# A change to a kernel

A Trainium2 kernel in raw Bass. Each change is traced through the code before it is run; then its result is given, and at the end why.

## The inputs

From the reference program:

~~~python
kernel_name = 'mk_seq_postln_d1_jaxref_r4_af8b33'
~~~

The reference program's inputs, by name, type and shape:

~~~text
L0_attn_x: float32 [8, 1024, 256]
L0_attn_Wq1: float32 [256, 256]
L0_attn_Wq2: float32 [256, 256]
L0_attn_Wk1: float32 [256, 256]
L0_attn_Wk2: float32 [256, 256]
L0_attn_Wv: float32 [512, 256]
L0_attn_Wc: float32 [256, 512]
L0_attn_gn_w: float32 [32]
L0_attn_gn_b: float32 [32]
L0_attn_gamma: float32 [32]
L0_attn_lq1: float32 [16, 1, 1]
L0_attn_lk1: float32 [16, 1, 1]
L0_attn_lq2: float32 [16, 1, 1]
L0_attn_lk2: float32 [16, 1, 1]
L0_ffn_wqkv: float32 [2, 256, 1536]
L0_ffn_q_scale: float32 [2, 64]
L0_ffn_k_scale: float32 [2, 64]
L0_ffn_wo: float32 [2, 512, 256]
L0_ffn_ln_g: float32 [2, 256]
L0_ffn_ln_b: float32 [2, 256]
L0_ffn_w1: float32 [2, 256, 1364]
L0_ffn_b1: float32 [2, 1364]
L0_ffn_w2: float32 [2, 682, 256]
L0_ffn_b2: float32 [2, 256]
~~~

## The kernel

This version passes the check below. Parts that the changes do not touch are left out, as marked.

~~~python
import math
from contextlib import ExitStack
import concourse.bass as bass
from concourse import mybir
F32 = mybir.dt.float32
F32R = mybir.dt.float32r
BF16 = mybir.dt.bfloat16
ALU = mybir.AluOpType
ACT = mybir.ActivationFunctionType
AX_X = mybir.AxisListType.X
P = 128
EPS = 1e-5
# ... lines 13 to 16 left out
VC = 2 * HS
# ... lines 18 to 24 left out
LAYERS = 2
LHEADS = 8
LD = 64
WIN = 8
HID = 682
HB = 6
HLAST = HID - (HB - 1) * P
HPAIR = 64 + HLAST
NORM_SHIFT = 10
def done(n):
    return n + START
def sent(n):
    return 16 * n + START
# ... lines 38 to 78 left out
def fbank(m, use):
    return 2 if (m + use) % 2 else 7
V_USE = (0, 5, 12, 18)
def score_cols(hp, n):
    return slice(hp % 2 * 256, hp % 2 * 256 + n)
# ... lines 84 to 88 left out
def program(nc, d, nb):
    assert nb % 2 == 0
    with ExitStack() as ctx:
        top = [nc.sbuf_base]
        places = {}
        def sb(name, shape, dt):
            n = 2 if dt == BF16 else 4
            for x in shape[1:]:
                n *= x
            at = (top[0] + 31) // 32 * 32
            top[0] = at + n
            places[name] = at
            return nc.alloc_sbuf_tensor_at(name, shape, dt, offset=at)
        def low_of(tile, name, shape):
            return nc.alloc_sbuf_tensor_at(name, shape, F32R, offset=places[tile])
        def over(tile, name, shape):
            return nc.alloc_sbuf_tensor_at(name, shape, F32, offset=places[tile])
        def sem(name):
            s = ctx.enter_context(nc.semaphore(name))
            counters.append(s)
            return s
        counters = []
        ps = ctx.enter_context(nc.psum_tensor("ps", [P, 8, 512], F32))
# ... lines 112 to 163 left out
        wql = low_of("wqkv0", "wql", [P, 2, 1536])
# ... lines 165 to 184 left out
        ptw = sb("ptw", [P, 4, 4, P], F32)
        oth = sb("oth", [P, 4, 512], F32R)
        otl = sb("otl", [P, 4, 512], F32R)
        cn = sb("cn", [P, 2, 512], F32)
        sqf = sb("sqf", [P, 2, 512], F32)
        cnl = low_of("cn", "cnl", [P, 2, 512])
        cnh = low_of("sqf", "cnh", [P, 2, 512])
        both = sb("both", [P, 2, 512], F32)
        assert top[0] <= base_late, top[0]
        top[0] = base_late
        wo = sb("wo", [P, 4, 256], F32)
        wol = low_of("wo", "wol", [P, 4, 256])
        woh = sb("woh", [P, 4, 256], F32R)
        xh = sb("xh", [P, 2, 2, P], F32R)
        xl = sb("xl", [P, 2, 2, P], F32R)
        w1 = sb("w1", [P, 2, 2 * HB - 1, P], F32)
# ... lines 201 to 213 stand in the diff
        sqx = sb("sqx", [P, 2, 512], F32)
        wqkv = [wqkv0, over("xf", "wqkv1", [P, 2, 1536])]
        assert places["sqx"] + 4096 == places["xf"] + 12288
        rlx = sb("rlx", [P, 512], F32)
        assert top[0] <= nc.sbuf_top, top[0]
        const_ready = sem("const_ready")
        w_ready = sem("w_ready")
        x_ready = [sem(f"x_ready{i}") for i in range(4)]
        ident_ready = sem("ident_ready")
        lam_ready = sem("lam_ready")
        proj_full = sem("proj_full")
        high_done = sem("high_done")
        rest_done = sem("rest_done")
        mid_done = sem("mid_done")
        low_done = sem("low_done")
        v_done = sem("v_done")
# ... lines 230 to 270 left out
        w2_ready = sem("w2_ready")
# ... lines 272 to 308 left out
        ssum_done = sem("ssum_done")
        fm_full = sem("fm_full")
        fc_done = sem("fc_done")
        fs_done = sem("fs_done")
        fv_full = sem("fv_full")
        fl_done = sem("fl_done")
        fr_done = sem("fr_done")
        fn_done = sem("fn_done")
        ch_done = sem("ch_done")
        cl_done = sem("cl_done")
        bw_full = sem("bw_full")
        b1_done = sem("b1_done")
        w1h_done = sem("w1h_done")
        w1l_done = sem("w1l_done")
        g_full = sem("g_full")
        gv_done = sem("gv_done")
        a_full = sem("a_full")
# ... lines 326 to 331 stand in the diff
        xf_sum = sem("xf_sum")
        xfc_sum = sem("xfc_sum")
        lm_full = sem("lm_full")
        lc_done = sem("lc_done")
        lq_done = sem("lq_done")
        lqc_sum = sem("lqc_sum")
        lvar_full = sem("lvar_full")
        ll_done = sem("ll_done")
        lr_done = sem("lr_done")
        last_done = sem("last_done")
        storedf = sem("storedf")
        TENSORS_A = 6
        ALL = nb * HEADS
        SLOTS_ALL = AHEAD + (ALL - 2) * SLOTS + 1
        ITER = nb * LAYERS
        LAST = ITER * WIN
        FIRST = 2 * nb * (LAYERS - 1)
# ... lines 349 to 351 left out
        def _(sp):
# ... lines 353 to 358 left out
            def load_x(b):
                for half in range(2):
                    if b >= 2:
                        sp.wait_ge(z_done, done((b - 2) * 4 + 2 * half + 2))
                    cols = slice(half * 512, half * 512 + 512)
                    sp.dma_start(xt[:, b % 2, :, cols], d["x"][b, :, :, cols].rearrange("c p t -> p c t")).then_inc(x_ready[b % 2 * 2 + half], 16)
            def store_x(b):
                for half in range(2):
                    cols = slice(half * 512, half * 512 + 512)
                    sp.wait_ge(norm_done, done(b * 2 + half + 1))
                    sp.dma_start(d["sx"][b, :, :, cols].rearrange("c p t -> p c t"), z[:, :, cols]).then_inc(stored[half], 16)
# ... lines 370 to 385 left out
            def values_out(g):
# ... lines 387 to 392 left out
                rows = slice(VC * (h % 4), VC * (h % 4 + 1))
                sp.dma_start(ya[rows, h // 4, :], wy[64:96, h % 2, :]).then_inc(y_ready[h % 2], 16)
                sp.dma_start(yb[rows, :], wy[96:128, h % 2, :]).then_inc(y_ready[h % 2], 16)
# ... lines 396 to 399 left out
            def load(lb, half):
# ... lines 401 to 403 left out
                if lb >= nb:
                    sp.wait_ge(storedb[half], sent(lb - nb + 1))
                sp.dma_start(xs[:, :, 1 + half * 512:513 + half * 512],
                             d["sx"][lb, :, :, half * 512:half * 512 + 512].rearrange("c p t -> p c t")).then_inc(xs_ready[half], 16)
            def load_second_phase():
                for u in range(UNROLL):
                    sp.wait_ge(op_ready[u], sent(12 * ALL // UNROLL))
                for half in range(2):
                    sp.wait_ge(stored[half], sent(1))
# ... lines 413 to 440 left out
            for half in range(2):
                sp.wait_ge(stored[half], sent(nb))
            def load_first(m):
                n = m - FIRST
                b, half = divmod(n, 2)
                if n:
                    sp.wait_ge(storedf, sent(n))
# ... lines 448 to 472 left out
            fill(b1, "b1", 0, b1_ready)
            fill(w2, "w2", 0, w2_ready)
# ... lines 475 to 479 left out
            for lb in range(ITER):
# ... lines 481 to 484 left out
                if lb == nb:
# ... lines 486 to 489 left out
                    sp.wait_ge(hh_done, done(lb * 2 * HB))
                    fill(w1, "w1", 1, w1_ready)
                    fill(b1, "b1", 1, b1_ready)
                if lb:
                    hand_over(2 * lb - 1)
                if lb == nb:
                    fill(w2, "w2", 1, w2_ready)
# ... lines 497 to 504 left out
            sp.wait_ge(storedf, sent(HALVES - FIRST))
        @block.tensor
        def _(pe):
            pe.wait_ge(w_ready, sent(TENSORS_A))
# ... lines 509 to 525 left out
            def project_qk(b, k, bank, kcs):
                c, n, half = k // 8, k % 8 // 2, k % 2
                if kcs[0] == 0:
                    pe.wait_ge(x_ready[b % 2 * 2 + half], sent(b // 2 + 1))
# ... lines 530 to 534 left out
            def project_v(b, n, bank, blocks):
                j, t = n // 2, n % 2
                if blocks[0] == 0:
                    pe.wait_ge(x_ready[b % 2 * 2 + t], sent(b // 2 + 1))
# ... lines 539 to 544 left out
            def project_out(b, n, bank, fs):
                oc, half = n % 2, n // 2
                for f in fs:
                    pe.wait_ge(yn_done, done(b * 4 + f + 1))
                    mmi = in_columns(bank, 0, 512, wc[:, f, oc * P:(oc + 1) * P],
# ... lines 550 to 588 left out
            def piece(g, k, slot):
                r, c0, w, _ = PIECES[k % 12]
                u, i = g % UNROLL, k // 12
                if k == 0:
                    pe.wait_ge(op_ready[u], sent((g - u) * 3 + 12))
# ... lines 594 to 602 left out
            def scores(g, kb, i):
                u = g % UNROLL
                if kb == 0:
                    if g:
                        extra_read(g - 1, i)
                    if i == 0:
                        pe.wait_ge(mrow_ready, sent(2 * g + 2))
# ... lines 610 to 706 left out
            def tail_out(n, f):
                b, oc, half = nb - 1, n % 2, n // 2
# ... lines 709 to 715 left out
                mmi = pe.matmul(ps[:, TAIL_BANK[n], :], wc[:, f, oc * P:(oc + 1) * P],
# ... lines 717 to 732 left out
            def project(W, n, bank, kc):
                cols = slice(n * 512, n * 512 + 512)
                if kc == 0 and W % (nb * WIN) == 0:
                    pe.wait_ge(wql_done, done(W // (nb * WIN) * 3 + n + 1))
                for i, (v, w) in enumerate(((xh, wqh), (xl, wqh), (xh, wql))):
                    mmi = pe.matmul(ps[:, bank, :], v[:, W % 2, kc, :], w[:, kc, cols],
# ... lines 739 to 753 left out
            def values(W, kc):
                m, c = half_of(W), W % 4
                if kc == 0:
# ... lines 757 to 771 left out
                    if m >= 0 and c == 3:
                        pe.wait_ge(hh_done, done(m * HB + 4))
                mmi = project(W, 2, fbank(m, V_USE[c]), kc)
# ... lines 775 to 793 left out
            def scores(W, hp):
# ... lines 795 to 803 left out
                for q in range(2):
                    rows = slice(64 * q, 64 * q + 64)
                    pe.matmul(ps[:, 4 + q, score_cols(hp, n)], qp[rows, hp, :],
                              kp[rows, hp, :, :].rearrange("p a k -> p (a k)")[:, 0:n], start=True, stop=True).then_inc(s_full, 1)
# ... lines 808 to 834 left out
            def attention_out(m, oc, fs, beside):
                if m < 0:
                    for f in fs:
                        tail_out(oc, f)
                    return
                if oc == 0 and fs[0] == 0:
# ... lines 841 to 844 left out
                if oc == 1 and fs[0] == 0:
# ... lines 846 to 849 left out
                cols = slice(oc * P, (oc + 1) * P)
                for f in fs:
                    for n, (w, v) in enumerate(((woh, oth), (woh, otl), (wol, oth))):
                        mmi = pe.matmul(ps[:, fbank(m, 1 + oc), :], w[:, f, cols], v[:, f, :],
# ... lines 854 to 856 left out
            def mean(m):
# ... lines 858 to 862 left out
                pe.matmul(ps[:, fbank(m, 3), :], mean_w[:], both[:, 0, :], start=True, stop=True).then_inc(fm_full, 1)
            def variance(m):
# ... lines 865 to 869 left out
                pe.matmul(ps[:, fbank(m, 4), :], mean_w[:], both[:, 1, :], start=True, stop=True).then_inc(fv_full, 1)
# ... lines 871 to 885 left out
            def weigh_bias(l):
                pe.wait_ge(lnp_ready, sent(l + 1))
                pe.wait_ge(w1_ready, sent(l + 1))
# ... lines 889 to 893 left out
            def inner(m, out, j, cols, kc, wait):
                if wait:
                    pe.wait_ge(ch_done, done(2 * m + kc + 1))
                pe.matmul(out, w1h[:, kc, j, cols], cnh[:, kc, :], start=kc == 0, stop=False)
                pe.matmul(out, w1l[:, kc, j, cols], cnh[:, kc, :], start=False, stop=False)
                if wait:
                    pe.wait_ge(cl_done, done(2 * m + kc + 1))
                return pe.matmul(out, w1h[:, kc, j, cols], cnl[:, kc, :], start=False, stop=kc == 1)
            def gate(m, j, beside, kcs=(0, 1)):
# ... lines 903 to 920 left out
                for kc in kcs:
                    if j < HB - 1:
                        mmi = inner(m, ps[:, fbank(m, 6 + j), :], j, slice(0, P), kc, j == 0)
                    else:
                        mmi = inner(m, ps[0:HPAIR, fbank(m, 6 + j), :], 2 * HB - 2, slice(0, HPAIR), kc, False)
                if kcs[-1] == 1:
                    mmi.then_inc(g_full, 1)
            def hidden(m, j, beside, kcs=(0, 1)):
                if m < 0:
                    if j == 0:
                        for kc in kcs:
                            tail_variance(1, kc)
                    return
                if kcs[0] == 1:
                    pass
                elif j == 0:
                    pe.wait_ge(gv_done, done(m * HB + 6))
                elif j == 1:
                    if beside:
                        pe.wait_ge(vt_done, done(4 * m + 7))
                else:
                    pe.wait_ge(hh_done, done(m * HB + j - 1))
                for kc in kcs:
                    mmi = inner(m, ps[:, fbank(m, 13 + j), :], HB - 1 + j, slice(0, P), kc, False)
                if kcs[-1] == 1:
                    mmi.then_inc(a_full, 1)
            def ffn_out(m, oc, js, beside):
# ... lines 948 to 961 stand in the diff
                m, c = half_of(W), W % 4
                if c == 0:
                    queries(W + 1, 0)
                    queries(W + 1, 1)
                    scores(W, 2)
                    scores(W, 3)
                    transpose_p(W, 0)
                    keys(W + 1, 0)
                    keys(W + 1, 1)
                    values(W, 0)
                    values(W, 1)
                    if W % (nb * WIN) == 4:
                        weigh_bias(W // (nb * WIN))
                    attention_out(m, 0, (0,), True)
                    transpose_p(W, 1)
                    attention_out(m, 0, (1,), True)
                    attention_out(m, 0, (2,), True)
# ... lines 979 to 1105 left out
            for oc in range(2):
                attention_out(m, oc, range(4), False)
# ... lines 1108 to 1115 left out
            for oc in range(2):
                ffn_out(m, oc, range(HB), False)
# ... lines 1118 to 1120 left out
        def _(act):
            act.wait_ge(w_ready, sent(TENSORS_A))
# ... lines 1123 to 1126 left out
            def high(b, k, bank):
                c, n, half = k // 8, k % 8 // 2, k % 2
                if b and k % 8 == 0:
                    for u in range(UNROLL):
                        last = (b - 1) * HEADS + 8 * c + 4 + u
                        act.wait_ge(op_ready[u], sent((last - u) * 3 + 12))
                act.wait_ge(proj_full, done(b * QKV_SLOTS + (k if k < 8 else k + 8) + 1))
                act.activation(part[:, 0, n, c, half * 512:half * 512 + 512], ps[:, bank, :], ACT.Copy).then_inc(high_done, 1)
            def middle(b, k):
                c, n, half = k // 8, k % 8 // 2, k % 2
                act.wait_ge(rest_done, done(b * 16 + k + 1))
                act.activation(part[:, 1, n, c, half * 512:half * 512 + 512], rest[:, k % 2, :], ACT.Copy).then_inc(mid_done, 1)
            def keep_v(b, n, bank):
# ... lines 1140 to 1143 left out
                act.activation(va[:, group % VGROUPS, 4 * t:4 * t + 4, :],
                               ps[:, bank, :].rearrange("p (k e) -> p k e", e=P), ACT.Copy).then_inc(v_done, 1)
# ... lines 1146 to 1167 left out
            def copy_out(g, half):
# ... lines 1169 to 1171 left out
                act.activation(ev[:, half * 512:half * 512 + 512], ps[:, 4 + half, :], ACT.Copy).then_inc(ev_done, 1)
# ... lines 1173 to 1213 left out
            def split_wqkv(l, n):
                if n == 0:
                    act.wait_ge(wq_ready[l], sent(1))
                if l and n == 0:
                    act.wait_ge(qk_full, done(nb * WIN))
                if l and n == 2:
                    act.wait_ge(v_full, done(nb * WIN))
                cols = slice(n * 512, n * 512 + 512)
                act.activation(wqh[:, :, cols], wqkv[l][:, :, cols], ACT.Copy).then_inc(wqh_done, 1)
            for g in range(ALL):
# ... lines 1224 to 1228 left out
                if g == ALL - 1:
                    split_wqkv(0, 0)
# ... lines 1231 to 1236 left out
                if g == ALL - 1:
                    split_wqkv(0, 1)
# ... lines 1239 to 1241 left out
                if g == ALL - 1:
                    split_wqkv(0, 2)
# ... lines 1244 to 1265 left out
            def values(W):
                act.wait_ge(v_full, done(W + 1))
                act.wait_ge(o_full, done(W * 4))
                act.activation(vt[:, W % 2, :], ps[:, fbank(half_of(W), V_USE[W % 4]), :], ACT.Copy).then_inc(vt_done, 1)
            def place_q(W):
# ... lines 1271 to 1273 left out
                act.activation(qp[:, :, :], ps[:, 3, :].rearrange("p (a k) -> p a k", a=4), ACT.Copy).then_inc(t_read, 1)
            def place_k(W):
# ... lines 1276 to 1278 left out
                act.activation(kp[:, :, W % 2, :], ps[:, 3, :].rearrange("p (a k) -> p a k", a=4), ACT.Copy).then_inc(t_read, 1)
# ... lines 1280 to 1286 left out
            def place_p(W, hp):
# ... lines 1288 to 1290 left out
                act.activation(ptw[:, hp, :, :].rearrange("p (q a) k -> p q a k", q=2)[:, :, 0:n, :],
                               ps[:, 3, :].rearrange("p (q a k) -> p q a k", q=2, a=2)[:, :, 0:n, :],
                               ACT.Copy).then_inc(t_read, 1)
            def split_wo(l):
                act.wait_ge(wo_ready, sent(l + 1))
                act.activation(woh[:, :, :], wo[:, :, :], ACT.Copy).then_inc(woh_done, 1)
            def heads_high(W):
# ... lines 1298 to 1301 left out
                act.activation(oth[:, :, c * P:(c + 1) * P], ps[:, 6, :].rearrange("p (a q) -> p a q", a=4),
                               ACT.Copy).then_inc(oh_done, 1)
# ... lines 1304 to 1311 left out
            def inverse_deviation(m):
# ... lines 1313 to 1318 left out
                act.activation(rlf[:, :], ps[:, fbank(m, 4), :], ACT.Ln, bias=eps_c[:, 0:1]).then_inc(fl_done, 1)
                act.wait_ge(fl_done, done(m + 1))
                act.activation(rlf[:, :], rlf[:, :], ACT.Exp, scale=-0.5).then_inc(fr_done, 1)
            def inputs_high(m):
                if m < 0:
                    return
                for kc in range(2):
                    act.wait_ge(fn_done, done(2 * m + kc + 1))
                    act.activation(cnh[:, kc, :], cn[:, kc, :], ACT.Copy).then_inc(ch_done, 1)
            def split_w1(l):
                act.wait_ge(lnp_ready, sent(l + 1))
                act.wait_ge(w1_ready, sent(l + 1))
                for kc in range(2):
                    act.activation(w1h[:, kc, :, :], w1[:, kc, :, :], ACT.Copy, scale=lnp[:, 0, kc:kc + 1]).then_inc(w1h_done, 1)
            def final_squares(m):
                n = m - FIRST
                if n < 0:
                    return
                act.wait_ge(lc_done, done(n + 1))
                act.wait_ge(lqc_sum, done(n))
                act.activation(sqx[:, :, :], xf[:, :, :], ACT.Square).then_inc(lq_done, 1)
            def final_inverse(m):
                n = m - FIRST
                if n < 0:
                    return
                act.wait_ge(lvar_full, done(n + 1))
                act.wait_ge(last_done, done(n))
                act.activation(rlx[:, :], ps[:, 6, :], ACT.Ln, bias=eps_c[:, 0:1]).then_inc(ll_done, 1)
                act.wait_ge(ll_done, done(n + 1))
                act.activation(rlx[:, :], rlx[:, :], ACT.Exp, scale=-0.5).then_inc(lr_done, 1)
            def gate_out(m, j):
                if m < 0:
# ... lines 1351 to 1357 stand in the diff
                                   bias=b1[:, j:j + 1]).then_inc(gv_done, 1)
                else:
                    act.activation(gb_[0:HPAIR, j, :], ps[0:HPAIR, fbank(m, 6 + j), :], ACT.Identity,
                                   bias=b1[0:HPAIR, 2 * HB - 2:2 * HB - 1]).then_inc(gv_done, 1)
            def gelu_table(m):
                if m >= 0:
                    act.preload_act_table_set("gelu_and_others")
            def gelu(m, j):
                if m < 0:
                    return
                act.wait_ge(gv_done, done(m * HB + j + 1))
                if j < HB - 1:
# ... lines 1370 to 1375 stand in the diff
            def attend(W):
                m, c = half_of(W), W % 4
                if c == 0:
                    exps(W, 0)
                    exps(W, 1)
                    place_p(W, 0)
                    exps(W, 2)
                    exps(W, 3)
                    squares(W + 1)
                    values(W)
                    place_p(W, 1)
                    inverse_norms(W + 1)
                    place_p(W, 2)
                    place_p(W, 3)
                    if W % (nb * WIN) == 4:
                        split_w1(W // (nb * WIN))
                    place_q(W + 1)
# ... lines 1393 to 1395 left out
                elif c == 1:
# ... lines 1397 to 1399 left out
                    place_p(W, 0)
                    squares(W + 1)
                    inputs_high(m)
                    inverse_norms(W + 1)
                    values(W)
                    place_p(W, 1)
                    exps(W, 2)
                    gate_out(m, 0)
                    gate_out(m, 1)
                    exps(W, 3)
                    place_p(W, 2)
                    gate_out(m, 2)
                    place_p(W, 3)
                    gate_out(m, 3)
                    place_q(W + 1)
                    place_k(W + 1)
                    heads_high(W)
# ... lines 1417 to 1422 stand in the diff
                    exps(W, 0)
                    exps(W, 1)
                    squares(W + 1)
                    final_inverse(m - 1)
                    place_p(W, 0)
                    values(W)
                    inverse_norms(W + 1)
                    gelu_table(m)
                    gelu(m, 0)
                    gelu(m, 1)
                    gelu(m, 2)
                    gelu(m, 3)
                    gelu(m, 4)
                    gelu(m, 5)
# ... lines 1437 to 1448 stand in the diff
                    if m < 0:
                        log_variance(nb - 1, 1, TAIL_VAR[1])
                        inverse_deviation_z(nb - 1, 1)
# ... lines 1452 to 1457 stand in the diff
                    inverse_norms(W + 1)
                    values(W)
                    place_p(W, 1)
                    exps(W, 3)
                    place_p(W, 2)
                    place_p(W, 3)
                    place_q(W + 1)
                    place_k(W + 1)
                    heads_high(W)
                    if W % (nb * WIN) == 3:
                        split_wo(W // (nb * WIN))
                    if W == nb * WIN - 1:
                        split_wqkv(1, 2)
            squares(0)
            inverse_norms(0)
            over_time(nb * 4 - 1)
            place_q(0)
            place_k(0)
            for W in range(LAST):
                attend(W)
            m = half_of(LAST)
            final_squares(m - 1)
            squared_deviations(m)
            final_inverse(m - 1)
            inverse_deviation(m)
            inputs_high(m)
            for j in range(HB):
                gate_out(m, j)
            gelu_table(m)
# ... lines 1487 to 1492 stand in the diff
        def _(dve):
            dve.memset(mc[:, :, :, :], NEG).then_inc(const_ready, 1)
            dve.memset(kt[96:128, :, :, :], -1.0).then_inc(const_ready, 1)
            dve.wait_ge(w_ready, sent(TENSORS_A))
            dve.tensor_copy(ident_b[:], identf[:]).then_inc(ident_ready, 1)
            dve.tensor_tensor(lam_t[:, :, :], lam_in[:, 0:2, :], lam_in[:, 2:4, :], ALU.mult).then_inc(lam_ready, 1)
            dve.wait_ge(lam_ready, done(2))
            dve.tensor_scalar(lam_t[:, :, :], lam_t[:, :, :], 1.0, None, ALU.add).then_inc(lam_ready, 1)
            dve.wait_ge(lam_ready, done(3))
            dve.reciprocal(lam_t[:, :, :], lam_t[:, :, :]).then_inc(lam_ready, 1)
            dve.wait_ge(lam_ready, done(4))
            dve.tensor_tensor(lam_t[:, 0, :], lam_t[:, 1, :], lam_t[:, 0, :], ALU.subtract).then_inc(lam_ready, 1)
            dve.wait_ge(lam_ready, done(5))
            dve.tensor_scalar(nlam[:, :, :], lam_t[:, 0, :].unsqueeze(2).broadcast_to([P, HEADS, VC]),
                              -LAMBDA_INIT, None, ALU.add).then_inc(lam_ready, 1)
            dve.tensor_tensor(gsc[:, :], gnp[:, 0:2], gnp[:, 2:3].broadcast_to([P, 2]), ALU.mult).then_inc(lam_ready, 1)
            dve.wait_ge(lam_ready, done(7))
            dve.tensor_scalar(gsc[:, :], gsc[:, :], 1.0 - LAMBDA_INIT, None, ALU.mult).then_inc(lam_ready, 1)
            dve.wait_ge(lam_ready, done(8))
            dve.wait_ge(const_ready, done(8))
            def residual(b, k, bank):
# ... lines 1514 to 1519 left out
                dve.tensor_tensor(rest[:, k % 2, :], ps[:, bank, :], part[:, 0, n, c, half * 512:half * 512 + 512],
                                  ALU.subtract).then_inc(rest_done, 1)
            def add_x(b, n, bank):
                oc, cols = n % 2, slice(n // 2 * 512, n // 2 * 512 + 512)
                dve.wait_ge(out_full, done(b * 4 + n + 1))
                if b:
                    dve.wait_ge(stored[n // 2], sent(b))
                dve.tensor_tensor(z[:, oc, cols], ps[:, bank, :], xt[:, b % 2, oc, cols], ALU.add).then_inc(z_done, 1)
            def centre_z(b, half, bank):
                zh = z[:, :, half * 512:half * 512 + 512]
                dve.wait_ge(mean_full, done(b * 2 + half + 1))
                dve.tensor_tensor(zh, zh, ps[:, bank, :].unsqueeze(1).broadcast_to([P, 2, 512]),
                                  ALU.subtract).then_inc(cen_done, 1)
            def divide_z(b, half):
                zh = z[:, :, half * 512:half * 512 + 512]
                dve.wait_ge(rs_done, done(b * 2 + half + 1))
                dve.tensor_tensor(zh, zh, rla[:, half, :].unsqueeze(1).broadcast_to([P, 2, 512]), ALU.mult).then_inc(norm_done, 1)
# ... lines 1537 to 1552 left out
            def two_parts(g, slot):
# ... lines 1554 to 1558 left out
                dve.tensor_tensor(nm[:, 1, :, :], mm[:, :, :], nm[:, 0, :, :], ALU.subtract).then_inc(nm_done, 1)
            def copy_maxima(g, slot):
                dve.wait_ge(max_full, done(slot + 1))
                if g:
                    dve.wait_ge(mrow_ready, sent(2 * g))
                dve.tensor_copy(mt[:, :], psb[0:32, bank_of(slot), 0:P]).then_inc(max_free, 1)
            def normalise_head(g):
                dve.wait_ge(rb_done, done(g + 1))
                if g >= 2:
                    dve.wait_ge(y_ready[g % 2], sent(g - g % 2))
                dve.tensor_tensor(wy[64:128, g % 2, :], ev[0:64, :], rb, ALU.mult).then_inc(wy_done, 1)
            def sum_group(J):
                for p in range(2):
                    dve.wait_ge(y_ready[p], sent(4 * J + 4))
# ... lines 1573 to 1579 left out
            def over_time(J):
                j = J % 4
                of = slice(j, j + 1)
                dve.wait_ge(gr_done, done(J + 1))
                dve.tensor_scalar(ga[:, of], gl[:, of], gsc[:, 0:1], None, ALU.mult).then_inc(ga_done, 1)
                dve.wait_ge(ga_done, done(J + 1))
                dve.tensor_tensor(gb[:, of], mv[:, of, 0], ga[:, of], ALU.mult).then_inc(gt_done, 1)
                dve.wait_ge(gt_done, done(J + 1))
                dve.tensor_scalar(gb[:, of], gb[:, of], -1.0, gsc[:, 1:2], ALU.mult, ALU.add).then_inc(gb_done, 1)
                dve.wait_ge(gb_done, done(J + 1))
                dve.tensor_scalar(ya[:, j, :], ya[:, j, :], ga[:, of], gb[:, of], ALU.mult, ALU.add).then_inc(yn_done, 1)
# ... lines 1591 to 1646 left out
            def scale_table(l, lo, n):
                t = tab[:, lo:lo + n, :, :].rearrange("p w a e -> p w (a e)")
                s = scl[:, l, :, :].rearrange("p a e -> p (a e)")
                dve.tensor_tensor(t, t, s.unsqueeze(1).broadcast_to([P, n, 4 * LD]), ALU.mult).then_inc(tab_done, 1)
            dve.wait_ge(tab_ready, sent(2))
# ... lines 1652 to 1654 left out
            def norms(W):
# ... lines 1656 to 1661 left out
                dve.tensor_scalar(rn[:, :], rn[:, :], 1e-24, float(2 ** (2 * NORM_SHIFT)),
                                  ALU.max, ALU.mult).then_inc(ssc_done, 1)
            def rotate_own(W):
# ... lines 1665 to 1674 left out
                dve.tensor_tensor(ra[:, :, :, :], src, t[:, :, 0:1, :].broadcast_to([P, 2, LHEADS, LD]),
                                  ALU.mult).then_inc(ra_done, 1)
            def rotate_other(W):
# ... lines 1678 to 1683 left out
                for lo, frm in ((0, 32), (32, 0)):
                    dve.tensor_tensor(rr[:, :, :, lo:lo + 32], src[:, :, :, frm:frm + 32],
                                      t[:, :, 1:2, lo:lo + 32].broadcast_to([P, 2, LHEADS, 32]),
                                      ALU.mult).then_inc(ra_done, 1)
            def combine(W):
# ... lines 1689 to 1696 left out
                dve.tensor_tensor(r3, r3, nt[:, :].unsqueeze(2).broadcast_to([P, 2 * LHEADS, LD]),
                                  ALU.mult).then_inc(rot_done, 1)
# ... lines 1699 to 1707 left out
            def normalise(W, hp):
# ... lines 1709 to 1712 left out
                dve.tensor_tensor(sm[:, hp, :, 0:n], sm[:, hp, :, 0:n],
                                  sumw[:, hp, :].unsqueeze(2).broadcast_to([P, 2, n]), ALU.mult).then_inc(p_ready, 1)
            def heads_out(W):
                if W < 0:
                    return
                cols = slice(W % 4 * P, W % 4 * P + P)
                dve.wait_ge(oh_done, done(W + 1))
                dve.tensor_tensor(otl[:, :, cols], ps[:, 6, :].rearrange("p (a q) -> p a q", a=4), oth[:, :, cols],
                                  ALU.subtract).then_inc(o_read, 1)
            def residual(m, oc):
                if m < 0:
                    add_x(nb - 1, oc, TAIL_BANK[oc])
                    return
                if m == 0 and oc == 0:
                    dve.wait_ge(edge_ready, done(1))
                at = slice(1 + m % 2 * 512, 513 + m % 2 * 512)
                dve.wait_ge(wo_full, done(2 * m + oc + 1))
                dve.tensor_tensor(xm[:, oc, at], ps[:, fbank(m, 1 + oc), :], xs[:, oc, at], ALU.add).then_inc(xm_done, 1)
            def centre(m):
# ... lines 1732 to 1737 left out
                for kc in range(2):
                    dve.tensor_tensor(cn[:, kc, :], xm[:, kc, at - kc:at - kc + 512], ps[:, fbank(m, 3), :],
                                      ALU.subtract).then_inc(fc_done, 1)
            def divide(m):
# ... lines 1742 to 1745 left out
                for kc in range(2):
                    dve.tensor_tensor(cn[:, kc, :], cn[:, kc, :], rlf[:, :], ALU.mult).then_inc(fn_done, 1)
            def add_bias(l):
                dve.wait_ge(b1_ready, sent(l + 1))
                dve.wait_ge(bw_full, done(l + 1))
                dve.tensor_tensor(b1[:, :], ps[:, 6, 0:2 * HB - 1], b1[:, :], ALU.add).then_inc(b1_done, 1)
            def split_w1(l):
                for kc in range(2):
                    dve.wait_ge(w1h_done, done(2 * l + kc + 1))
                    dve.scalar_tensor_tensor(w1l[:, kc, :, :], w1[:, kc, :, :], lnp[:, 0, kc:kc + 1], w1h[:, kc, :, :],
                                             ALU.mult, ALU.subtract).then_inc(w1l_done, 1)
            def final_add(m):
# ... lines 1758 to 1761 left out
                dve.wait_ge(xf_ready, sent(n + 1))
                dve.tensor_tensor(xf[:, :, :], xo[:, :, :], xf[:, :, :], ALU.add).then_inc(xf_sum, 1)
            def final_centre(m):
                n = m - FIRST
                if n < 0:
                    return
                dve.wait_ge(lm_full, done(n + 1))
                dve.tensor_tensor(xf[:, :, :], xf[:, :, :], ps[:, 6, :].unsqueeze(1).broadcast_to([P, 2, 512]),
                                  ALU.subtract).then_inc(lc_done, 1)
            def final_normalise(m):
                n = m - FIRST
                if n < 0:
                    return
                dve.wait_ge(lr_done, done(n + 1))
                dve.tensor_tensor(xf[:, :, :], xf[:, :, :], rlx[:, :].unsqueeze(1).broadcast_to([P, 2, 512]),
                                  ALU.mult).then_inc(last_done, 1)
# ... lines 1778 to 1792 stand in the diff
                lb, half = divmod(m, 2)
                if oc == 0:
                    dve.wait_ge(b2_ready, sent(m // (2 * nb) + 1))
                    if m <= FIRST:
                        dve.wait_ge(storedb[1 - half], sent((m + 1) // 2))
                    else:
                        dve.wait_ge(xf_sum, done(m - FIRST))
                dve.wait_ge(w2_full, done(2 * m + oc + 1))
                dve.scalar_tensor_tensor(xo[:, oc, :], ps[:, fbank(m, 19 + oc), :], b2[:, oc:oc + 1],
                                         xm[:, oc, 1 + half * 512:513 + half * 512], ALU.add, ALU.add).then_inc(xo_done, 1)
            def attend(W):
                m, c = half_of(W), W % 4
                if c == 0:
                    largest(W, 0)
                    largest(W, 1)
                    heads_out(W - 1)
# ... lines 1809 to 1847 left out
                elif c == 2:
# ... lines 1849 to 1868 left out
                    if W == nb * WIN - 2 or W == nb * WIN + 2:
                        n = W // (nb * WIN)
                        dve.wait_ge(tab_ready, sent(3 + n))
# ... lines 1872 to 1919 left out
        def _(pool):
# ... lines 1921 to 1931 left out
            def low_parts(b, k):
                c, n, half = k // 8, k % 8 // 2, k % 2
                pool.wait_ge(mid_done, done(b * 16 + k + 1))
                pool.tensor_tensor(part[:, 2, n, c, half * 512:half * 512 + 512], rest[:, k % 2, :],
                                   part[:, 1, n, c, half * 512:half * 512 + 512], ALU.subtract).then_inc(low_done, 1)
            def place_values(g):
# ... lines 1938 to 1943 left out
                pool.tensor_tensor(vs[:, g % 2, :, :], v, nlam[:, h:h + 1, :].broadcast_to([P, 8, VC]),
                                   ALU.mult).then_inc(vs_ready, 1)
# ... lines 1946 to 1954 left out
            def window_step(kb):
                if kb == 1:
                    for u in range(UNROLL):
                        pool.wait_ge(op_ready[u], sent(12 * ALL // UNROLL))
# ... lines 1959 to 1974 left out
            def split_wqkv(l, n):
                cols = slice(n * 512, n * 512 + 512)
                pool.wait_ge(wqh_done, done(l * 3 + n + 1))
                pool.tensor_tensor(wql[:, :, cols], wqkv[l][:, :, cols], wqh[:, :, cols], ALU.subtract).then_inc(wql_done, 1)
            for g in range(ALL):
                for kb in range(8):
# ... lines 1981 to 1990 left out
                    if g == ALL - 1 and kb in (2, 4, 6):
                        split_wqkv(0, kb // 2 - 1)
            def combine(W):
                pool.wait_ge(rn_done, done(W + 1))
                pool.wait_ge(rot_done, done(W))
                pool.tensor_tensor(nt[:, :], rn2[:, :], rn2[:, :], ALU.mult).then_inc(nt_done, 1)
                pool.wait_ge(nt_done, done(W * 4 + 1))
                pool.tensor_tensor(nt[:, :], nt[:, :], rn[:, :], ALU.mult).then_inc(nt_done, 1)
                pool.wait_ge(nt_done, done(W * 4 + 2))
                pool.tensor_scalar(nt[:, :], nt[:, :], -0.5, 1.5, ALU.mult, ALU.add).then_inc(nt_done, 1)
                pool.wait_ge(nt_done, done(W * 4 + 3))
                pool.tensor_tensor(nt[:, :], nt[:, :], rn2[:, :], ALU.mult).then_inc(nt_done, 1)
            def sum_channels(m):
                at = 1 + m % 2 * 512
                pool.wait_ge(xm_done, done(2 * m + 2))
                pool.wait_ge(fm_full, done(m))
                pool.tensor_tensor(both[:, 0, :], xm[:, 0, at:at + 512], xm[:, 1, at - 1:at + 511], ALU.add).then_inc(xsum_done, 1)
            def sum_squares(m):
                pool.wait_ge(fs_done, done(m + 1))
                pool.wait_ge(fv_full, done(m))
                pool.tensor_tensor(both[:, 1, :], sqf[:, 0, :], sqf[:, 1, :], ALU.add).then_inc(ssum_done, 1)
            def inputs_low(m):
# ... lines 2013 to 2018 stand in the diff
                    return
                pool.wait_ge(xf_sum, done(n + 1))
                pool.wait_ge(lm_full, done(n))
                pool.tensor_tensor(bothf[:, 0, :], xf[:, 0, :], xf[:, 1, :], ALU.add).then_inc(xfc_sum, 1)
            def final_sum_squares(m):
                n = m - FIRST
                if n < 0:
                    return
                pool.wait_ge(lq_done, done(n + 1))
                pool.wait_ge(lvar_full, done(n))
                pool.tensor_tensor(bothf[:, 1, :], sqx[:, 0, :], sqx[:, 1, :], ALU.add).then_inc(lqc_sum, 1)
            def split_wo(l):
                pool.wait_ge(woh_done, done(l + 1))
                pool.tensor_tensor(wol[:, :, :], wo[:, :, :], woh[:, :, :], ALU.subtract).then_inc(wol_done, 1)
            def split_x(W):
                if W >= LAST:
                    return
                lb, w = divmod(W, WIN)
                if w % 4 == 0:
                    pool.wait_ge(xs_ready[w // 4], sent(lb + 1))
                if W >= 2:
                    pool.wait_ge(v_full, done(W - 1))
                for kc in range(2):
                    at = w * P + 1 - kc
                    i = pool.tensor_copy(xh[:, W % 2, kc, :], xs[:, kc, at:at + P])
                i.then_inc(xh_done, 1)
                pool.wait_ge(xh_done, done(W + 1))
                for kc in range(2):
                    at = w * P + 1 - kc
                    i = pool.tensor_tensor(xl[:, W % 2, kc, :], xs[:, kc, at:at + P], xh[:, W % 2, kc, :], ALU.subtract)
                i.then_inc(xl_done, 1)
            pool.wait_ge(z_done, done((nb - 1) * 4))
            pool.wait_ge(k2_ready, done(3))
            split_x(0)
            split_x(1)
            combine(0)
            for W in range(LAST):
                m = half_of(W)
                if m >= 0 and W % 4 == 1:
                    inputs_low(m)
                if W + 1 < LAST:
                    combine(W + 1)
                split_x(W + 2)
                if W == nb * WIN - 2:
                    split_wqkv(1, 0)
                    split_wqkv(1, 1)
                if W == nb * WIN - 1:
                    split_wqkv(1, 2)
                if W == 3:
                    for half in range(2):
                        pool.wait_ge(stored[half], sent(nb))
                    pool.memset(xm[:, :, 0:1], 0.0).then_inc(edge_ready, 1)
                if W % (nb * WIN) == 3:
                    split_wo(W // (nb * WIN))
                if m >= 0 and W % 4 == 0:
                    final_channels(m - 1)
                    sum_channels(m)
# ... lines 2076 to 2087 stand in the diff
    f = np.float32
    n = WIN * P
    half = np.arange(0, LD, 2, dtype=f)
    inv = f(1.0) / f(10000.0) ** (half / f(LD))
    t = np.arange(n, dtype=f)
    ang = t[:, None] * inv[None, :]
    base = (half + f(0.4 * LD)) / f(1.4 * LD)
    decay = base[None, :].astype(f) ** ((t - n // 2) / f(64.0))[:, None]
    cos, sin = np.cos(ang), np.sin(ang)
    up = f(2.0 ** NORM_SHIFT)
    rows = [np.concatenate([cos, cos], 1) * np.concatenate([decay, decay], 1) * f(8.0) * up,
            np.concatenate([-sin, sin], 1) * np.concatenate([decay, decay], 1) * f(8.0) * up,
            np.concatenate([cos, cos], 1) / np.concatenate([decay, decay], 1) * up,
            np.concatenate([-sin, sin], 1) / np.concatenate([decay, decay], 1) * up]
    tab = np.stack(rows, 1).astype(f)
    return tab.reshape(WIN, P, 4, LD).transpose(1, 0, 2, 3)
def layouts(inp):
# ... lines 2105 to 2107 left out
    nb = f["attn_x"].shape[0]
# ... lines 2109 to 2125 left out
    tiles[..., 2 * HB - 2, 0:HLAST] = w1[:, :, :, 0, last:]
    tiles[..., 2 * HB - 2, 64:HPAIR] = w1[:, :, :, 1, last:]
    out["w1"] = flat(tiles.transpose(0, 2, 1, 3, 4))
    w2 = np.pad(f["ffn_w2"], [(0, 0), (0, HB * P - HID), (0, 0)])
    out["w2"] = flat(w2.reshape(LAYERS, HB, P, 256).transpose(0, 2, 1, 3))
    b1 = f["ffn_b1"].reshape(LAYERS, 2, HID)
    bias = np.zeros((LAYERS, 2 * HB - 1, P), np.float32)
    bias[:, 0:HB - 1] = b1[:, 1, :last].reshape(LAYERS, HB - 1, P)
    bias[:, HB - 1:2 * HB - 2] = b1[:, 0, :last].reshape(LAYERS, HB - 1, P)
    bias[:, 2 * HB - 2, 0:HLAST] = b1[:, 0, last:]
    bias[:, 2 * HB - 2, 64:HPAIR] = b1[:, 1, last:]
    out["b1"] = flat(bias.transpose(0, 2, 1))
# ... lines 2138 to 2145 left out
_INS = ["x", "wqk", "wv", "wc", "gnp", "lam", "identf", "wqkv", "wo", "w1", "w2", "b1", "b2", "lnp", "scl", "tabc"]
# ... lines 2147 to 2153 left out
    nb = laid["x"].shape[0]
# ... lines 2155 to 2164 left out
~~~

## The check

Each version is built for the chip and then run in the instruction-level simulator with its race detector on. The run must end, and the outputs must be finite and agree with the reference within bounds. A version can fail by a data race, a semaphore race, a deadlock, NaN or inf, wrong values, a read of memory that it has not written, or a refusal by the build. The simulator fills memory that was never written with NaN and refuses most reads of bytes that still belong to an earlier tile.

## Change 1, to the kernel above

~~~diff
--- before.py
+++ after.py
@@ -201,13 +201,16 @@
         w1l = low_of("w1", "w1l", [P, 2, 2 * HB - 1, P])
         w1h = sb("w1h", [P, 2, 2 * HB - 1, P], F32R)
         w2 = sb("w2", [P, HB, 256], F32)
+        w2l = low_of("w2", "w2l", [P, HB, 256])
+        w2h = sb("w2h", [P, HB, 256], F32R)
         lnp = sb("lnp", [P, 2, 2], F32)
         b1 = sb("b1", [P, 2 * HB - 1], F32)
         b2 = sb("b2", [P, 2], F32)
         xm = sb("xm", [P, 2, 1025], F32)
         gb_ = sb("gates", [P, HB, 512], F32)
         glast = sb("glast", [HLAST, 512], F32)
-        hh = sb("hh", [P, HB, 512], F32)
+        hhl = low_of("gates", "hhl", [P, HB, 512])
+        hhh = sb("hhh", [P, HB, 512], F32R)
         xo = sb("xo", [P, 2, 512], F32)
         xf = sb("xf", [P, 2, 512], F32)
         bothf = sb("bothf", [P, 2, 512], F32)
@@ -326,6 +329,10 @@
         ge_done = sem("ge_done")
         hh_done = sem("hh_done")
         w2_full = sem("w2_full")
+        hhh_done = sem("hhh_done")
+        hhl_done = sem("hhl_done")
+        w2h_done = sem("w2h_done")
+        w2l_done = sem("w2l_done")
         xo_done = sem("xo_done")
         storedb = [sem(f"storedb{h}") for h in range(2)]
         xf_ready = sem("xf_ready")
@@ -948,14 +955,17 @@
                 if m < 0:
                     return
                 if oc == 0 and js[0] == 0:
-                    pe.wait_ge(w2_ready, sent(m // (2 * nb) + 1))
-                    pe.wait_ge(hh_done, done(m * HB + 6))
+                    pe.wait_ge(w2l_done, done(m // (2 * nb) + 1))
                 if oc == 1 and js[0] == 0 and beside:
                     pe.wait_ge(vt_done, done(4 * m + 8))
                 for j in js:
                     rows = slice(0, P if j < HB - 1 else HLAST)
-                    mmi = pe.matmul(ps[:, fbank(m, 19 + oc), :], w2[rows, j, oc * P:(oc + 1) * P], hh[rows, j, :],
-                                    start=j == 0, stop=j == HB - 1)
+                    out, cols = ps[:, fbank(m, 19 + oc), :], slice(oc * P, (oc + 1) * P)
+                    if oc == 0:
+                        pe.wait_ge(hhl_done, done(m * HB + j + 1))
+                    pe.matmul(out, w2h[rows, j, cols], hhh[rows, j, :], start=j == 0, stop=False)
+                    pe.matmul(out, w2l[rows, j, cols], hhh[rows, j, :], start=False, stop=False)
+                    mmi = pe.matmul(out, w2h[rows, j, cols], hhl[rows, j, :], start=False, stop=j == HB - 1)
                 if js[-1] == HB - 1:
                     mmi.then_inc(w2_full, 1)
             def attend(W):
@@ -1351,7 +1361,7 @@
                     return
                 if j == 0:
                     act.wait_ge(b1_done, done(m // (2 * nb) + 1))
-                    act.wait_ge(hh_done, done(m * HB))
+                    act.wait_ge(w2_full, done(2 * m))
                 act.wait_ge(g_full, done(m * HB + j + 1))
                 if j < HB - 1:
                     act.activation(gb_[:, j, :], ps[:, fbank(m, 6 + j), :], ACT.Identity,
@@ -1370,6 +1380,15 @@
                     act.activation(gb_[:, j, :], gb_[:, j, :], ACT.Gelu).then_inc(ge_done, 1)
                 else:
                     act.activation(glast[:, :], gb_[64:HPAIR, j, :], ACT.Gelu).then_inc(ge_done, 1)
+            def inner_high(m, j):
+                if m < 0:
+                    return
+                rows = slice(0, P if j < HB - 1 else HLAST)
+                act.wait_ge(hh_done, done(m * HB + j + 1))
+                act.activation(hhh[rows, j, :], gb_[rows, j, :], ACT.Copy).then_inc(hhh_done, 1)
+            def split_w2(l):
+                act.wait_ge(w2_ready, sent(l + 1))
+                act.activation(w2h[:, :, :], w2[:, :, :], ACT.Copy).then_inc(w2h_done, 1)
             def exp_table(m):
                 if m >= 0:
                     act.preload_act_table_set("natural_log_exp_and_others")
@@ -1417,6 +1436,8 @@
                     gate_out(m, 4)
                     gate_out(m, 5)
                     final_squares(m - 1)
+                    if W % (nb * WIN) == 5:
+                        split_w2(W // (nb * WIN))
                     if m < 0:
                         squares_z(nb - 1, 1)
                 elif c == 2:
@@ -1437,12 +1458,17 @@
                     exp_table(m)
                     exps(W, 2)
                     exps(W, 3)
+                    inner_high(m, 0)
                     place_p(W, 1)
+                    inner_high(m, 1)
+                    inner_high(m, 2)
                     place_p(W, 2)
                     place_p(W, 3)
                     place_q(W + 1)
                     place_k(W + 1)
                     heads_high(W)
+                    inner_high(m, 3)
+                    inner_high(m, 4)
                     if W == nb * WIN - 2:
                         split_wqkv(1, 0)
                         split_wqkv(1, 1)
@@ -1452,6 +1478,7 @@
                 else:
                     exps(W, 0)
                     exps(W, 1)
+                    inner_high(m, 5)
                     exps(W, 2)
                     place_p(W, 0)
                     squares(W + 1)
@@ -1487,6 +1514,8 @@
             for j in range(HB):
                 gelu(m, j)
             exp_table(m)
+            for j in range(HB):
+                inner_high(m, j)
             final_squares(m)
             final_inverse(m)
         @block.vector
@@ -1778,15 +1807,13 @@
             def gated(m, j):
                 if m < 0:
                     return
-                if j == 0:
-                    dve.wait_ge(w2_full, done(2 * m))
                 dve.wait_ge(ge_done, done(m * HB + j + 1))
                 if j < HB - 1:
                     dve.wait_ge(a_full, done(m * (HB - 1) + j + 1))
-                    dve.scalar_tensor_tensor(hh[:, j, :], ps[:, fbank(m, 13 + j), :], b1[:, HB - 1 + j:HB + j], gb_[:, j, :],
+                    dve.scalar_tensor_tensor(gb_[:, j, :], ps[:, fbank(m, 13 + j), :], b1[:, HB - 1 + j:HB + j], gb_[:, j, :],
                                              ALU.add, ALU.mult).then_inc(hh_done, 1)
                 else:
-                    dve.tensor_tensor(hh[0:HLAST, j, :], gb_[0:HLAST, j, :], glast[:, :], ALU.mult).then_inc(hh_done, 1)
+                    dve.tensor_tensor(gb_[0:HLAST, j, :], gb_[0:HLAST, j, :], glast[:, :], ALU.mult).then_inc(hh_done, 1)
             def output(m, oc):
                 if m < 0:
                     return
@@ -2013,6 +2040,15 @@
                 for kc in range(2):
                     pool.wait_ge(ch_done, done(2 * m + kc + 1))
                     pool.tensor_tensor(cnl[:, kc, :], cn[:, kc, :], cnh[:, kc, :], ALU.subtract).then_inc(cl_done, 1)
+            def inner_low(m, j):
+                if m < 0:
+                    return
+                rows = slice(0, P if j < HB - 1 else HLAST)
+                pool.wait_ge(hhh_done, done(m * HB + j + 1))
+                pool.tensor_tensor(hhl[rows, j, :], gb_[rows, j, :], hhh[rows, j, :], ALU.subtract).then_inc(hhl_done, 1)
+            def split_w2(l):
+                pool.wait_ge(w2h_done, done(l + 1))
+                pool.tensor_tensor(w2l[:, :, :], w2[:, :, :], w2h[:, :, :], ALU.subtract).then_inc(w2l_done, 1)
             def final_channels(m):
                 n = m - FIRST
                 if n < 0:
@@ -2076,12 +2112,21 @@
                     sum_squares(m)
                 if m >= 0 and W % 4 == 1:
                     final_sum_squares(m - 1)
+                if W % (nb * WIN) == 5:
+                    split_w2(W // (nb * WIN))
+                if W % 4 == 2:
+                    for j in range(5):
+                        inner_low(m, j)
+                if W % 4 == 3:
+                    inner_low(m, 5)
             m = half_of(LAST)
             final_channels(m - 1)
             sum_channels(m)
             final_sum_squares(m - 1)
             sum_squares(m)
             inputs_low(m)
+            for j in range(HB):
+                inner_low(m, j)
             final_channels(m)
             final_sum_squares(m)
 def rotary_tables(np):
~~~

### Trace

1. The hunks, in order.
   - Allocation: adds `w2l` over `w2`, new `w2h` (6·256·4 = 6144 bytes), `hhl` over `gates`; `hhh` takes the place of `hh` at 12288 bytes.
   - Four semaphores: `hhh_done`, `hhl_done`, `w2h_done`, `w2l_done`.
   - PE `ffn_out`: three matmuls per j into `fbank(m, 19 + oc)`; the waits on `w2_ready` and `hh_done` 6 go, and waits on `w2l_done` and per-j `hhl_done` come.
   - ACT `gate_out`: `hh_done` becomes `w2_full` `done(2 * m)`.
   - ACT: `inner_high`, `split_w2`, and calls in c = 1, 2, 3 and the tail.
   - DVE `gated`: output in place in `gb_`; the `w2_full` wait goes.
   - Pool: `inner_low`, `split_w2`, and calls at `W % (nb * WIN) == 5`, at `W % 4` of 2 and 3 and in the tail.

2. Space. Growth is 6144 bytes per partition, everything after `w2` shifting by that amount. `places["sqx"] + 4096 == places["xf"] + 12288` still holds: xf 4096, bothf 4096, then sqx. `base_late` and the tensors before it are left out, so the total against `nc.sbuf_top` cannot be formed, nor can the overlap with first-phase tensors.

3. Operand legality. Stationary and moving operands `w2h`, `w2l`, `hhh`, `hhl` are all F32R, written by ACT `Copy` or Pool `tensor_tensor` in SBUF. Pool touches no PSUM here. The row slices are 0:128 and 0:HLAST with HLAST = 682 − 640 = 42, starting at partition 0. The kernel already uses the same pattern for `cnh`, `cnl`. Nothing illegal appears.

4. Is each low part written before it is read? `gated(m, j)` writes `gb_[.., j, :]` and raises `hh_done`; ACT waits `done(m * HB + j + 1)` and writes `hhh`; Pool waits `hhh_done` and writes `hhl` over the same `gb_` bytes; PE waits `hhl_done` `done(m * HB + j + 1)`. For m = 0, j = 0 the values are 1, 1, 1; for j = 5 they are 6. Both factors are written in the rows that PE reads. For oc = 1 the waits are absent, but PE has already passed count 6m + 6 in oc = 0.

5. For j = 5, `gelu` reads `gb_[64:HPAIR, 5, :]` into `glast`, and `gated` writes `gb_[0:42, 5, :]`. `ge_done` 6 orders them and the rows are disjoint.

6. Can the next half overwrite `gb_` while PE reads `hhl`? `gate_out(m, 0)` waits `w2_full` `done(2 * m)`, so both output groups of half m − 1 are complete. `hhh` of half m is written later on that same ACT stream. Covered. The removed DVE wait on `w2_full` protected `hh`; the ACT wait plus `ge_done` replaces it.

7. The weights. `split_w2(0)` waits `w2_ready` 1, Pool waits `w2h_done` 1, and PE waits `w2l_done` 1. For layer 1, SP refills `w2` after `hand_over(2 * lb - 1)`, whose body is left out; the old kernel also needed PE's last w2 read finished there. ACT's second write of `w2h` follows `w2_ready` 2, so it inherits that order.

8. Could the streams deadlock? In c = 2, ACT's `inner_high(m, 3)` and `(m, 4)` come after `heads_high(W)`; Pool's `inner_low` 0..4 come after `split_x(W + 2)`, which PE's c = 3 projections need. In c = 3 Pool waits `v_full` `done(W + 1)` before `inner_low(m, 5)`, so PE must issue `values(W)` before the j = 5 part of ffn_out. The PE and DVE orders of c = 2 and c = 3 are left out, so this stays undecided.

9. Removed waits in `ffn_out`. The old `pe.wait_ge(hh_done, done(m * HB + 6))` stood before the first matmul. Did it protect anything besides `hh`? Output bank for oc = 0 is `fbank(m, 19)`. `hidden(m, 4)` writes `fbank(m, 17)`. Since `(m + 19) % 2 == (m + 17) % 2`, they are one bank, 2 or 7. DVE reads that bank in `gated(m, 4)`: `ps[:, fbank(m, 13 + j), :]` with j = 4, and signals `hh_done` count 6m + 5.

10. What holds PE's new first matmul, `start=j == 0`, behind that read? Its waits are `w2l_done` and `hhl_done` `done(6m + 1)`. The latter means Pool's `inner_low(m, 0)`, after ACT's `inner_high(m, 0)`, after `gated(m, 0)`. It says nothing of `gated(m, 4)`. PE's last `hidden` wait, at j = 4, is `hh_done` `done(m * HB + 3)`: gated 0, 1, 2. In c = 3 `values` adds only `hh_done` `done(m * HB + 4)`: gated 0..3.

11. Could something close this in the steady loop? In c = 3 ACT issues `exps(W, 0)` after `inner_high(m, 4)`, which waited on `hh_done` 6m + 5. If PE waits on probabilities of that W before `ffn_out`, the order follows transitively. The PE order there is left out.

12. The tail has no such attention work. The printed part is `ffn_out(m, oc, range(HB), False)` directly after the left-out lines, with no `beside` wait. ACT runs gelu 0..5, `exp_table`, then `inner_high(m, 0)`, which waits only `hh_done` 6m + 1. Pool then runs `inner_low(m, 0)` and `hhl_done` reaches 6m + 1. On DVE, `gated(m, 4)` needs `ge_done` 6m + 5 and `a_full` 5m + 5. ACT's issue of gelu 4 before `inner_high(m, 0)` enables that DVE op but does not wait for it. PE, having issued `hidden(m, 4)`, may start the output group while DVE reads or has yet to read the bank. `mmi.then_inc(a_full, 1)` only lets DVE begin.

13. Do the later per-j waits help? `hhl_done` 6m + 5, at j = 4, does imply `gated(m, 4)` is done, but the start matmul and those of j = 0..3 have by then written the bank. The Trainium skill's PSUM page says two engines on one bank × quadrant must be kept apart by semaphores, and that the chip does not arbitrate. Here they touch the very same bytes: an unordered write after read.

14. Bank for oc = 1: `fbank(m, 20)` shares with uses 18 and 16. In the tail, PE passes `hhl_done` 6m + 6 before it, so every gated read is finished. No fault there.

15. Weighing. The split arithmetic, buffer reuse and weight reload are ordered by printed lines as far as those go. Space and the loop orders of c = 2 and c = 3 are unseen. The firm finding is the dropped `hh_done` 6 wait: PE's first output matmul in the tail is not ordered with DVE's read of `hidden(m, 4)` in the same bank. A lucky timing would leave values right, but a race detector should report the pair. The forecast is a data race on PSUM.

Verdict before the run: it fails with a data race (chance of passing: 10 in 100).

### Result

The version deadlocked.

~~~text
DeadlockException: Deadlock detected!
simulate(): machine quiescent with 15 timeline(s) still parked — deadlock:
  Core 0: PE waits for PL, PL waits for ACT, ACT waits for PE.
  Core 0: PE is stuck at I-53405 (Matmult, kernel.py:966): hhl_done (Sem221) is 153 and must be >= 154. PL I-99003 (TensorTensor, kernel.py:2048) would add 1, but comes 1 instruction after I-99001, where PL is stuck; 102 more instructions would add to it.
  Core 0: PL is stuck at I-99001 (TensorTensor, kernel.py:2005): wqh_done (Sem163) is 69 and must be >= 70. ACT I-72776 (Activation, kernel.py:1232) would add 1, but comes 7 instructions after I-72764, where ACT is stuck.
  Core 0: ACT is stuck at I-72764 (EventSemaphore, just before kernel.py:13
~~~

## Trying a fix

PE's `ffn_out` needs `hhl_done` 154 but has 153; Pool sits in `split_wqkv`, needing `wqh_done` 70 but having 69. ACT's line is cut. With START likely 64, these are counts 90 (m = 14, j = 5) and 6 (`split_wqkv(1, 2)`, W = `nb * WIN - 1`). ACT issues that split last in c = 3, behind work needing PE. Change 1 put Pool's `inner_low(m, 5)` after its split, closing the ring. `split_wo` repeats the slip at `W % (nb * WIN) == 3`, once m >= 0. A repair must put `inner_low(m, 5)` before both splits; right after `split_x(W + 2)` does so, keeping the order already passed. Steps 9 to 13's separate fault also needs mending: PE must wait for `gated(m, 4)`, `hh_done` 6m + 5.

~~~diff
--- before.py
+++ after.py
@@ -957,4 +957,5 @@
                 if oc == 0 and js[0] == 0:
                     pe.wait_ge(w2l_done, done(m // (2 * nb) + 1))
+                    pe.wait_ge(hh_done, done(m * HB + 5))
                 if oc == 1 and js[0] == 0 and beside:
                     pe.wait_ge(vt_done, done(4 * m + 8))
@@ -2096,4 +2097,6 @@
                     combine(W + 1)
                 split_x(W + 2)
+                if W % 4 == 3:
+                    inner_low(m, 5)
                 if W == nb * WIN - 2:
                     split_wqkv(1, 0)
@@ -2118,6 +2121,4 @@
                     for j in range(5):
                         inner_low(m, j)
-                if W % 4 == 3:
-                    inner_low(m, 5)
             m = half_of(LAST)
             final_channels(m - 1)
~~~

Pool now needs only ACT's early `inner_high(m, 5)` before it releases PE, so both later splits can follow ACT. The restored wait orders PE's start matmul after DVE's read of the shared bank; it asks for one count less than the original wait at the same place, and `gated` does not depend on `ffn_out` of its own half, so a new ring is unlikely. Unseen second-layer reloads and numeric bounds remain the main risk. Chance of passing: 82 in 100.

The patched version passed the check.

The run confirms that the patch cures the deadlock by order, though not run on a chip. No run tested the `hh_done` wait or the `split_wo` case alone. START is a guess at a left-out line. That a repair "must" move `inner_low(m, 5)` is too strong: ACT's splits could be moved ahead of the work that needs PE instead, which no run tried. "only ACT's early `inner_high(m, 5)`" is false: `combine(W + 1)` and `split_x(W + 2)`, with waits on `rn_done` and `v_full`, still precede Pool's `inner_low(m, 5)`. PE gives up starting the output group before `gated(m, 4)`. In window `nb * WIN - 2`, `inner_low` 0 to 4 still follow two splits, which passed.

## Why change 1 failed

The rule comes from the code and the message: a queue stopped at a wait cannot reach the increment behind it, so work that another engine needs must not stand behind a wait that can end only after that engine has gone past its own wait for the work, whether it feeds the wait directly or through a third engine. Before the change, `ffn_out` waited for DVE's `hh_done`, for the loaded `w2` and, for oc = 1 with `beside`, for ACT's `vt_done`; none of its own waits was on Pool. Pool could therefore stand at a split until ACT reached the end of its window. A chip would hang too, since the Trainium skill's page on debugging hangs lists unsatisfiable semaphore waits as a cause.

The trace in hindsight. Step 8 went wrong. It looked at Pool's `split_x(W + 2)` and its `v_full` wait, then left the question undecided, without visiting `if W == nb * WIN - 1: split_wqkv(1, 2)`, which stands between `split_x` and `inner_low(m, 5)`. The printed ACT code places the matching split at the end of `attend(W)` for the same W, after `place_k(W + 1)` and `heads_high(W)`. Running that one special window by hand would have exposed the danger. PE's order in c = 3 is left out and ACT's line is cut, so that ACT stood there for PE rests on the first line of the message.

Step 15 then ranked a hazard of the tail as the first failure, and the run stopped long before the tail. Steps 9, 10, 12 and 13 hold on that hazard: the first output matmul lacks an order with `gated(m, 4)`. The patched version adds `pe.wait_ge(hh_done, done(m * HB + 5))`, so it does not have that fault. No run shows the race itself, and PE's tail lines 1108 to 1115 are left out, so the hazard rests on the printed waits.

To carry over. When a change makes one engine wait on new work appended to another engine's loop, list every wait ahead of that work, those in conditional blocks included, and in the windows where it fires check whether it needs something the first engine gives, directly or through a third, only after it has that work.
